# Full three-phase kernel: layernorm, MoE and convolution front end; per-channel state recurrence as block Toeplitz products; output projection, with hand-placed semaphores

A Trainium2 kernel in raw Bass, reviewed for correctness before it was run.

## The reference

~~~python
import numpy as np
import jax
import jax.numpy as jnp
def _softmax(x, axis=-1):
    return jax.nn.softmax(x, axis=axis)
def _gelu(x):
    return jax.nn.gelu(x, approximate=True)
def _silu(x):
    return jax.nn.silu(x)
def _sigmoid(x):
    return jax.nn.sigmoid(x)
def _layernorm(x, axis=-1, eps=1e-05):
    m = jnp.mean(x, axis=axis, keepdims=True)
    v = jnp.var(x, axis=axis, keepdims=True)
    return (x - m) / jnp.sqrt(v + eps)
def _scatter_add(tgt, idx, src, axis=0):
    return tgt.at[idx].add(src)
def _segment_sum(src, seg, n):
    return jax.ops.segment_sum(src, seg, n)
kernel_name = 'mk_prb_d1_jaxref_r4_4bfa24'
def setup_inputs(seed: int=0):
    np.random.seed(seed)
    _w = jnp.asarray
    def _L0_attn_setup():
        import jax, jax.numpy as jnp
        import numpy as np
        D_MODEL = 256
        EXP = 2
        D_IN = D_MODEL * EXP
        D_STATE = 16
        CONV_D = 4
        BATCH = 4
        SEQ = 512
        def _rmsnorm(x, w, eps=1e-06):
            return x * jax.lax.rsqrt(jnp.mean(x * x, axis=-1, keepdims=True) + eps) * w
        key = jax.random.key(seed)
        ks = jax.random.split(key, 8)
        sd = 1.0 / np.sqrt(D_MODEL)
        sdi = 1.0 / np.sqrt(D_IN)
        return {'x': jax.random.normal(ks[0], (BATCH, SEQ, D_MODEL), jnp.float32), 'norm_w': jnp.ones((D_MODEL,), jnp.float32), 'Win': jax.random.normal(ks[1], (D_MODEL, D_IN), jnp.float32) * sd, 'b_in': jnp.zeros((D_IN,), jnp.float32), 'conv_w': jax.random.normal(ks[2], (D_IN, 1, CONV_D), jnp.float32) * 0.5, 'conv_b': jnp.zeros((D_IN,), jnp.float32), 'A': jax.random.normal(ks[3], (D_IN, D_STATE, D_STATE), jnp.float32) * 0.1, 'Bm': jax.random.normal(ks[4], (D_IN, D_STATE, 1), jnp.float32), 'Cm': jax.random.normal(ks[5], (D_IN, 1, D_STATE), jnp.float32), 'Wout': jax.random.normal(ks[6], (D_IN, D_MODEL), jnp.float32) * sdi, 'b_out': jnp.zeros((D_MODEL,), jnp.float32)}
    _L0_attn_in = _L0_attn_setup()
    def _L0_ffn_setup():
        import jax, jax.numpy as jnp
        import numpy as np
        TOP_K = 2
        key = jax.random.key(seed)
        ks = jax.random.split(key, 8)
        B, S, D = (2, 512, 256)
        N_r, N_s = (16, 2)
        u = jax.random.normal(ks[0], (B, S, D), dtype=jnp.float32)
        centroids = jax.random.normal(ks[1], (N_r, D), dtype=jnp.float32)
        expert_biases = jnp.zeros((N_r,), dtype=jnp.float32)
        Wr = jax.random.normal(ks[2], (N_r, D, D), dtype=jnp.float32) * (1.0 / np.sqrt(D))
        br = jax.random.normal(ks[3], (N_r, D), dtype=jnp.float32) * 0.01
        Ws = jax.random.normal(ks[4], (N_s, D, D), dtype=jnp.float32) * (1.0 / np.sqrt(D))
        bs = jax.random.normal(ks[5], (N_s, D), dtype=jnp.float32) * 0.01
        return {'u': u, 'centroids': centroids, 'expert_biases': expert_biases, 'Wr': Wr, 'br': br, 'Ws': Ws, 'bs': bs}
    _L0_ffn_in = _L0_ffn_setup()
    _d = {'L0_attn_x': _L0_attn_in['x'], 'L0_attn_norm_w': _L0_attn_in['norm_w'], 'L0_attn_Win': _L0_attn_in['Win'], 'L0_attn_b_in': _L0_attn_in['b_in'], 'L0_attn_conv_w': _L0_attn_in['conv_w'], 'L0_attn_conv_b': _L0_attn_in['conv_b'], 'L0_attn_A': _L0_attn_in['A'], 'L0_attn_Bm': _L0_attn_in['Bm'], 'L0_attn_Cm': _L0_attn_in['Cm'], 'L0_attn_Wout': _L0_attn_in['Wout'], 'L0_attn_b_out': _L0_attn_in['b_out'], 'L0_ffn_centroids': _L0_ffn_in['centroids'], 'L0_ffn_expert_biases': _L0_ffn_in['expert_biases'], 'L0_ffn_Wr': _L0_ffn_in['Wr'], 'L0_ffn_br': _L0_ffn_in['br'], 'L0_ffn_Ws': _L0_ffn_in['Ws'], 'L0_ffn_bs': _L0_ffn_in['bs']}
    _x0 = _d['L0_attn_x']
    _d['L0_attn_x'] = jax.random.normal(jax.random.fold_in(jax.random.key(seed), 1), (8, 1024, 256), dtype=_x0.dtype)
    del _x0
    return _d
def reference(L0_attn_x, L0_attn_norm_w, L0_attn_Win, L0_attn_b_in, L0_attn_conv_w, L0_attn_conv_b, L0_attn_A, L0_attn_Bm, L0_attn_Cm, L0_attn_Wout, L0_attn_b_out, L0_ffn_centroids, L0_ffn_expert_biases, L0_ffn_Wr, L0_ffn_br, L0_ffn_Ws, L0_ffn_bs):
    def _L0_attn_ref(x, norm_w, Win, b_in, conv_w, conv_b, A, Bm, Cm, Wout, b_out):
        import jax, jax.numpy as jnp
        import numpy as np
        D_MODEL = 256
        EXP = 2
        D_IN = D_MODEL * EXP
        D_STATE = 16
        CONV_D = 4
        BATCH = 4
        SEQ = 512
        def _rmsnorm(x, w, eps=1e-06):
            return x * jax.lax.rsqrt(jnp.mean(x * x, axis=-1, keepdims=True) + eps) * w
        res = x
        h = _rmsnorm(x, norm_w)
        u = h @ Win + b_in
        u = u.transpose(0, 2, 1)
        u = jax.lax.conv_general_dilated(u, conv_w, window_strides=(1,), padding=[(CONV_D - 1, 0)], feature_group_count=D_IN, dimension_numbers=('NCH', 'OIH', 'NCH')) + conv_b[None, :, None]
        u = u.transpose(0, 2, 1)
        Bv = Bm[:, :, 0]
        Cv = Cm[:, 0, :]
        def step(hc, u_t):
            hc = jnp.einsum('bdr,drs->bds', hc, A) + u_t[:, :, None] * Bv[None]
            y = jnp.einsum('bds,ds->bd', hc, Cv)
            return (hc, y)
        h0 = jnp.zeros((x.shape[0], D_IN, D_STATE), u.dtype)
        _, ys = jax.lax.scan(step, h0, u.transpose(1, 0, 2))
        y = ys.transpose(1, 0, 2)
        return y @ Wout + b_out + res
    def _L0_ffn_ref(u, centroids, expert_biases, Wr, br, Ws, bs):
        import jax, jax.numpy as jnp
        import numpy as np
        TOP_K = 2
        N_r = centroids.shape[0]
        N_s = Ws.shape[0]
        raw_scores = jnp.einsum('bsd,ed->bse', u, centroids)
        s = jax.nn.softmax(raw_scores + expert_biases, axis=-1)
        topk_vals, topk_idx = jax.lax.top_k(s, TOP_K)
        g_topk = jnp.sum(jax.nn.one_hot(topk_idx, N_r, dtype=s.dtype) * topk_vals[..., None], axis=-2)
        xe = jnp.einsum('bsd,eod->bseo', u, Wr) + br
        routed = jnp.einsum('bse,bseo->bso', g_topk, xe)
        shared = (jnp.einsum('bsd,eod->bso', u, Ws) + jnp.sum(bs, axis=0)) / N_s
        return u + routed + shared
    x = L0_attn_x
    xn = _layernorm(x, axis=-1)
    x = x + _L0_attn_ref(xn, L0_attn_norm_w, L0_attn_Win, L0_attn_b_in, L0_attn_conv_w, L0_attn_conv_b, L0_attn_A, L0_attn_Bm, L0_attn_Cm, L0_attn_Wout, L0_attn_b_out) + _L0_ffn_ref(xn, L0_ffn_centroids, L0_ffn_expert_biases, L0_ffn_Wr, L0_ffn_br, L0_ffn_Ws, L0_ffn_bs)
    return x
_drawn_inputs = setup_inputs
def setup_inputs(seed=0):
    import zlib
    import numpy as np
    out = dict(_drawn_inputs(seed))
    spreads = {'L0_attn_norm_w': (1.0, 0.2),
     'L0_attn_b_in': (0.0, 0.1),
     'L0_attn_conv_b': (0.0, 0.1),
     'L0_attn_b_out': (0.0, 0.474),
     'L0_ffn_expert_biases': (0.0, 2.0)}
    factors = {'L0_ffn_br': 33.845, 'L0_ffn_bs': 47.955}
    for name, (base, spread) in spreads.items():
        noise = np.random.default_rng([zlib.crc32(name.encode()), seed]).standard_normal(out[name].shape)
        drawn = base * np.exp(spread * noise) if base else spread * noise
        out[name] = jnp.asarray(drawn.astype(out[name].dtype))
    for name, factor in factors.items():
        out[name] = (out[name] * factor).astype(out[name].dtype)
    return out
~~~

## The kernel

A first version; none has passed the check yet.

The kernel computes layernorm, a state-space branch and a top-2 mixture of experts over 8192 tokens, and sums them with the residual. Phase 1 runs a software pipeline over 64 token tiles: while one tile's expert pairs accumulate, the next tile is normalised, transposed, projected, gated and convolved. Phase 2 replaces the sequential scan by matrix powers built through doubling, a Toeplitz table in DRAM and a short recurrence over 128-token chunks. Phase 3 projects the result through `Wout` and adds the stored partial sums.

~~~python
import numpy as np
import concourse.bass as bass
from concourse import mybir
from contextlib import ExitStack
F32 = mybir.dt.float32
U32 = mybir.dt.uint32
ALU = mybir.AluOpType
ACT = mybir.ActivationFunctionType
AX = mybir.AxisListType
P = 128
BATCH, SEQ, D = 8, 1024, 256
DIN, NST, TAPS = 512, 16, 4
NE, NSH, TOPK = 16, 2, 2
NTOK = BATCH * SEQ
NT = NTOK // P
NCH = SEQ // P
KD = D // P
KI = DIN // P
CG = P // NST
NG = DIN // CG
GB = 4
NB = NG // GB
CB = CG * GB
HALO = TAPS - 1
PAIRS = NE // 2
LEVELS = 7
TROWS = 2 * P - 1
def wait_apart(eng, sem, value, constants, count):
    if not isinstance(value, int):
        value = eng.snap(value)
    eng.wait_ge(constants, count)
    eng.wait_ge(sem, value)
def phase1(nc, t, U, partial):
    ctx = ExitStack()
    with ctx:
        def sb(name, shape, dt=F32):
            return ctx.enter_context(nc.sbuf_tensor(name, shape, dt))
        def pb(name, shape, dt=F32):
            return ctx.enter_context(nc.psum_tensor(name, shape, dt))
        def sem(name):
            return ctx.enter_context(nc.semaphore(name))
        W = sb("W", [P, KD, NE * D])
        WS = sb("WS", [P, KD, D])
        WSraw = sb("WSraw", [P, KD, NSH, D])
        WIN = sb("WIN", [P, KD, DIN])
        CT = sb("CT", [P, KD, NE])
        normw = sb("normw", [P, KD])
        bin_ = sb("bin_", [P, KI])
        convw = sb("convw", [P, KI, TAPS])
        convb = sb("convb", [P, KI])
        ebias = sb("ebias", [P, NE])
        BR = sb("BR", [NE + 1, D])
        brow = sb("brow", [1, NSH + 1, D])
        ident = sb("ident", [P, P])
        iota = sb("iota", [P, NE])
        keep = sb("keep", [P, NT])
        mhalf = sb("mhalf", [P, 1])
        epsln = sb("epsln", [P, 1])
        epsrms = sb("epsrms", [P, 1])
        X = sb("X", [P, 2, D])
        bn = sb("bn", [P, 2, 6])
        mv = sb("mv", [P, 2, 2])
        veps = sb("veps", [P, 2])
        rstd = sb("rstd", [P, 2])
        msq = sb("msq", [P, 2])
        msqe = sb("msqe", [P, 2])
        rrms = sb("rrms", [P, 2])
        XH = sb("XH", [P, 2, 2, D])
        XT = sb("XT", [P, 2, 2 * KD, P])
        acc = sb("acc", [P, 2, D])
        uT = sb("uT", [P, 2, KI, HALO + P])
        vT = sb("vT", [P, KI, P])
        sc = sb("sc", [P, NE])
        scm = sb("scm", [P, NE])
        smax = sb("smax", [P, 1])
        ex = sb("ex", [P, NE])
        esum = sb("esum", [P, 1])
        rsum = sb("rsum", [P, 1])
        pr = sb("pr", [P, NE])
        top8 = sb("top8", [P, 8])
        idx8 = sb("idx8", [P, 8], U32)
        idxf = sb("idxf", [P, 8])
        gate1 = sb("gate1", [P, NE])
        gate2 = sb("gate2", [P, NE])
        gate = sb("gate", [P, 2, NE + 1])
        gT = sb("gT", [NE + 1, P])
        psX = pb("psX", [P, 2 * KD, P])
        psU = pb("psU", [P, KI, P])
        psV = pb("psV", [P, KI, P])
        psG = pb("psG", [P, 512])
        psS = pb("psS", [P, 512])
        psF = [pb(f"psF{n}", [P, 2, D]) for n in range(2)]
        s_const = sem("p1_const_loaded")
        s_w = sem("p1_weights_loaded")
        s_prep = sem("p1_weights_prepared")
        s_x = [sem(f"p1_x_loaded{q}") for q in range(2)]
        s_bn = sem("p1_bn_stats")
        s_mv = sem("p1_mean_var")
        s_pool = sem("p1_pool_steps")
        s_rstd = sem("p1_rstd")
        s_rrms = sem("p1_rrms")
        s_xn = sem("p1_xn")
        s_h = sem("p1_h")
        s_r0 = sem("p1_residual")
        s_psX = sem("p1_transposed")
        s_XT = sem("p1_XT")
        s_psU = sem("p1_projected")
        s_u = sem("p1_u")
        s_conv = sem("p1_conv_steps")
        s_halo = sem("p1_halo")
        s_psV = sem("p1_v_transposed")
        s_U = sem("p1_U_written")
        s_psG = sem("p1_scores")
        s_gs = sem("p1_gate_steps")
        s_scm = sem("p1_scores_shifted")
        s_ex = sem("p1_exp")
        s_gate = sem("p1_gate")
        s_gTps = sem("p1_gate_transposed")
        s_gT = sem("p1_gT")
        s_psS = sem("p1_shared")
        s_psF = sem("p1_expert_pair")
        s_free = sem("p1_expert_bank_free")
        s_acc = sem("p1_accumulated")
        s_st = [sem(f"p1_partial_stored{q}") for q in range(2)]
        NCONST = 11
        GSTEPS = 8
        xs, rs = t["x"], partial
        block = ctx.enter_context(nc.Block())
        @block.sync
        def _(sp):
            for dst, src in ((CT[:], t["cT"]), (normw[:], t["normw"]), (bin_[:], t["b_in"]),
                             (convw[:], t["conv_w"]), (convb[:], t["conv_b"]), (ebias[:], t["ebias"]),
                             (BR[1:NE + 1, :], t["br"]), (brow[:, 0:NSH, :], t["bs"]),
                             (brow[:, NSH, :], t["b_out"]), (ident[:], t["ident"]), (iota[:], t["iota"])):
                sp.dma_start(dst, src).then_inc(s_const, 16)
            def load(i, n, q, steady):
                if steady:
                    wait_apart(sp, s_r0, i - 1, s_const, 16 * NCONST)
                sp.dma_start(X[:, q, :], xs[bass.ts(i, P), :]).then_inc(s_x[q], 16)
            def store(i, q):
                wait_apart(sp, s_acc, (NE + 1) * (i + 1), s_const, 16 * NCONST)
                sp.dma_start(rs[bass.ts(i, P), :], acc[:, q, :]).then_inc(s_st[q], 16)
            load(0, 0, 0, False)
            sp.dma_start(WIN[:], t["win"]).then_inc(s_w, 16)
            sp.dma_start(WSraw[:], t["ws"]).then_inc(s_w, 16)
            sp.dma_start(keep[:], t["keep"]).then_inc(s_w, 16)
            load(1, 0, 1, False)
            for e in range(4):
                n = NE * D // 4
                sp.dma_start(W[:, :, e * n:(e + 1) * n], t["wr"][:, :, e * n:(e + 1) * n]).then_inc(s_w, 16)
            with sp.Fori(0, NT // 2 - 1) as p:
                for q in range(2):
                    load(2 * p + 2 + q, p + 1, q, True)
                    store(2 * p + q, q)
            for q in range(2):
                store(NT - 2 + q, q)
            for q in range(2):
                sp.wait_ge(s_st[q], 16 * (NT // 2))
        @block.gpsimd
        def _(pool):
            nc.gpsimd.memset(epsln[:], 1e-5)
            nc.gpsimd.memset(epsrms[:], 1e-6)
            nc.gpsimd.memset(mhalf[:], -0.5).then_inc(s_pool, 1)
            pool.wait_ge(s_pool, 1)
            def stats(i, q):
                pool.wait_ge(s_mv, i + 1)
                if not isinstance(i, int) or i >= 2:
                    pool.wait_ge(s_h, i - 1)
                nc.gpsimd.tensor_tensor(veps[:, q:q + 1], mv[:, q, 1:2], epsln[:], ALU.add).then_inc(s_pool, 1)
                pool.wait_ge(s_pool, 4 * i + 2)
                nc.gpsimd.tensor_tensor(rstd[:, q:q + 1], veps[:, q:q + 1], mhalf[:], ALU.pow).then_inc(s_rstd, 1)
                pool.wait_ge(s_rstd, i + 1)
                nc.gpsimd.tensor_tensor(msq[:, q:q + 1], rstd[:, q:q + 1], rstd[:, q:q + 1], ALU.mult).then_inc(s_pool, 1)
                pool.wait_ge(s_pool, 4 * i + 3)
                nc.gpsimd.tensor_tensor(msqe[:, q:q + 1], msq[:, q:q + 1], mv[:, q, 1:2], ALU.mult).then_inc(s_pool, 1)
                pool.wait_ge(s_pool, 4 * i + 4)
                nc.gpsimd.tensor_tensor(veps[:, q:q + 1], msqe[:, q:q + 1], epsrms[:], ALU.add).then_inc(s_pool, 1)
                pool.wait_ge(s_pool, 4 * i + 5)
                nc.gpsimd.tensor_tensor(rrms[:, q:q + 1], veps[:, q:q + 1], mhalf[:], ALU.pow).then_inc(s_rrms, 1)
            stats(0, 0)
            stats(1, 1)
            with pool.Fori(1, NT // 2) as p:
                stats(2 * p, 0)
                stats(2 * p + 1, 1)
        @block.scalar
        def _(act):
            act.wait_ge(s_const, 16 * NCONST)
            def front(i, q):
                act.wait_ge(s_psX, i + 1)
                nc.scalar.activation(XT[:, q, :, :], psX[:], ACT.Copy).then_inc(s_XT, 1)
                act.wait_ge(s_psU, i + 1)
                act.wait_ge(s_halo, i + 1)
                for j in range(KI):
                    last = nc.scalar.activation(uT[:, q, j, HALO:HALO + P], psU[:, j, :], ACT.Identity,
                                                bias=bin_[:, j:j + 1])
                last.then_inc(s_u, 1)
                act.wait_ge(s_scm, i + 1)
                nc.scalar.activation(ex[:], scm[:], ACT.Exp, accum_out=esum[:]).then_inc(s_ex, 1)
                act.wait_ge(s_psV, i + 1)
                nc.scalar.activation(U[:, i, :], psV[:].rearrange("p a b -> p (a b)"), ACT.Copy).then_inc(s_U, 1)
                act.wait_ge(s_gTps, i + 1)
                nc.scalar.activation(gT[:], psG[0:NE + 1, 0:P], ACT.Copy).then_inc(s_gT, 1)
            front(0, 0)
            front(1, 1)
            with act.Fori(1, NT // 2) as p:
                front(2 * p, 0)
                front(2 * p + 1, 1)
        @block.tensor
        def _(pe):
            pe.wait_ge(s_const, 16 * NCONST)
            pe.wait_ge(s_prep, 1)
            def transposes(i, q):
                pe.wait_ge(s_h, i + 1)
                pe.wait_ge(s_XT, i)
                for j in range(2 * KD):
                    last = nc.tensor.transpose(psX[:, j, :], XH[:, q, j // KD, (j % KD) * P:(j % KD + 1) * P],
                                               ident[:])
                last.then_inc(s_psX, 1)
            def project(i, q):
                pe.wait_ge(s_XT, i + 1)
                pe.wait_ge(s_u, i)
                for j in range(KI):
                    for k in range(KD):
                        last = nc.tensor.matmul(psU[:, j, :], WIN[:, k, j * P:(j + 1) * P], XT[:, q, KD + k, :],
                                                start=(k == 0), stop=(k == KD - 1))
                last.then_inc(s_psU, 1)
                pe.wait_ge(s_gT, i)
                for k in range(KD):
                    last = nc.tensor.matmul(psG[:, 0:NE], XT[:, q, k, :], CT[:, k, :],
                                            start=(k == 0), stop=(k == KD - 1))
                last.then_inc(s_psG, 1)
            def turn(i, q):
                pe.wait_ge(s_conv, 16 * (i + 1))
                pe.wait_ge(s_U, i)
                for j in range(KI):
                    last = nc.tensor.transpose(psV[:, j, :], vT[:, j, :], ident[:])
                last.then_inc(s_psV, 1)
                pe.wait_ge(s_gate, i + 1)
                nc.tensor.transpose(psG[0:NE + 1, 0:P], gate[:, q, :], ident[:]).then_inc(s_gTps, 1)
            def pair(i, q, e):
                pe.wait_ge(s_free, PAIRS * i + e + 1)
                for k in range(KD):
                    last = nc.tensor.matmul(psF[e % 2][:].rearrange("p a b -> p (a b)"), XT[:, q, k, :],
                                            W[:, k, e * 2 * D:(e + 1) * 2 * D], start=(k == 0), stop=(k == KD - 1))
                last.then_inc(s_psF, 1)
            def shared(i, q):
                pe.wait_ge(s_acc, (NE + 1) * i)
                pe.wait_ge(s_gT, i + 1)
                for k in range(KD):
                    nc.tensor.matmul(psS[:, 0:D], XT[:, q, k, :], WS[:, k, :], start=(k == 0), stop=False)
                nc.tensor.matmul(psS[:, 0:D], gT[:], BR[:], start=False, stop=True).then_inc(s_psS, 1)
            def main(i, q, nxt):
                if nxt is not None:
                    transposes(*nxt)
                shared(i, q)
                for e in range(PAIRS):
                    pair(i, q, e)
                    if nxt is not None and e == 1:
                        project(*nxt)
                    if nxt is not None and e == PAIRS - 2:
                        turn(*nxt)
            transposes(0, 0)
            project(0, 0)
            turn(0, 0)
            pe.wait_ge(s_w, 16 * 7)
            with pe.Fori(0, NT // 2 - 1) as p:
                main(2 * p, 0, (2 * p + 1, 1))
                main(2 * p + 1, 1, (2 * p + 2, 0))
            main(NT - 2, 0, (NT - 1, 1))
            main(NT - 1, 1, None)
        @block.vector
        def _(dve):
            dve.wait_ge(s_const, 16 * NCONST)
            dve.wait_ge(s_w, 16 * 3)
            nc.vector.tensor_tensor(brow[:, 0, :], brow[:, 0, :], brow[:, 1, :], ALU.add).then_inc(s_gs, 1)
            for k in range(KD):
                nc.vector.tensor_scalar(WIN[:, k, :], WIN[:, k, :], normw[:, k:k + 1], None, ALU.mult)
            nc.vector.tensor_tensor(WS[:], WSraw[:, :, 0, :], WSraw[:, :, 1, :], ALU.add).then_inc(s_gs, 1)
            nc.vector.memset(uT[:, 0, :, 0:HALO], 0.0).then_inc(s_halo, 1)
            dve.wait_ge(s_gs, 2)
            nc.vector.tensor_scalar(WS[:], WS[:], 1.0 / NSH, None, ALU.mult)
            nc.vector.scalar_tensor_tensor(BR[0:1, :], brow[:, 0, :], 1.0 / NSH, brow[:, NSH, :],
                                           ALU.mult, ALU.add)
            nc.vector.memset(gate[:, :, 0:1], 1.0).then_inc(s_prep, 1)
            dve.sem_inc(s_free, 2)
            def norm(i, q, n):
                dve.wait_ge(s_x[q], 16 * n)
                nc.vector.bn_stats(bn[:, q, :], X[:, q, :]).then_inc(s_bn, 1)
                wait_apart(dve, s_bn, i + 1, s_const, 16 * NCONST)
                nc.vector.bn_aggr(mv[:, q, :], bn[:, q, :]).then_inc(s_mv, 1)
            def apply(i, q):
                dve.wait_ge(s_mv, i + 1)
                dve.wait_ge(s_rstd, i + 1)
                nc.vector.tensor_scalar(XH[:, q, 0, :], X[:, q, :], mv[:, q, 0:1], rstd[:, q:q + 1],
                                        ALU.subtract, ALU.mult).then_inc(s_xn, 1)
                dve.wait_ge(s_xn, i + 1)
                dve.wait_ge(s_rrms, i + 1)
                nc.vector.tensor_scalar(XH[:, q, 1, :], XH[:, q, 0, :], rrms[:, q:q + 1], None,
                                        ALU.mult).then_inc(s_h, 1)
            def residual(i, q):
                dve.wait_ge(s_st[q], 16 * ((i - q) // 2) if isinstance(i, int) else 8 * (i - q))
                nc.vector.scalar_tensor_tensor(acc[:, q, :], XH[:, q, 0, :], 2.0, X[:, q, :],
                                               ALU.mult, ALU.add).then_inc(s_r0, 1)
            def scores(i, q):
                b = GSTEPS * i + 2
                dve.wait_ge(s_psG, i + 1)
                nc.vector.tensor_tensor(sc[:], psG[:, 0:NE], ebias[:], ALU.add).then_inc(s_gs, 1)
                dve.wait_ge(s_gs, b + 1)
                nc.vector.reduce_max(smax[:], sc[:], AX.X).then_inc(s_gs, 1)
                dve.wait_ge(s_gs, b + 2)
                nc.vector.tensor_scalar(scm[:], sc[:], smax[:], None, ALU.subtract).then_inc(s_scm, 1)
            def gates(i, q):
                b = GSTEPS * i + 4
                dve.wait_ge(s_ex, i + 1)
                nc.vector.reciprocal(rsum[:], esum[:]).then_inc(s_gs, 1)
                dve.wait_ge(s_gs, b + 1)
                nc.vector.tensor_scalar(pr[:], ex[:], rsum[:], None, ALU.mult).then_inc(s_gs, 1)
                wait_apart(dve, s_gs, b + 2, s_const, 16 * NCONST)
                nc.vector.max(top8[:], pr[:]).then_inc(s_gs, 1)
                wait_apart(dve, s_gs, b + 3, s_const, 16 * NCONST)
                nc.vector.max_index(idx8[:], top8[:], pr[:]).then_inc(s_gs, 1)
                dve.wait_ge(s_gs, b + 4)
                nc.vector.tensor_copy(idxf[:], idx8[:]).then_inc(s_gs, 1)
                dve.wait_ge(s_gs, b + 5)
                nc.vector.scalar_tensor_tensor(gate1[:], iota[:], idxf[:, 0:1], pr[:], ALU.is_equal, ALU.mult)
                nc.vector.scalar_tensor_tensor(gate2[:], iota[:], idxf[:, 1:2], pr[:], ALU.is_equal,
                                               ALU.mult).then_inc(s_gs, 1)
                dve.wait_ge(s_gs, b + 6)
                nc.vector.tensor_tensor(gate[:, q, 1:NE + 1], gate1[:], gate2[:], ALU.add).then_inc(s_gate, 1)
            def conv(i, q, nxt_halo):
                dve.wait_ge(s_u, i + 1)
                if not isinstance(i, int) or i >= 1:
                    dve.wait_ge(s_psV, i)
                for k in range(TAPS):
                    for j in range(KI):
                        src, w = uT[:, q, j, k:k + P], convw[:, j, k:k + 1]
                        if k == 0:
                            op = nc.vector.tensor_scalar(vT[:, j, :], src, w, convb[:, j:j + 1], ALU.mult, ALU.add)
                        else:
                            dve.wait_ge(s_conv, 16 * i + 4 * (k - 1) + j + 1)
                            op = nc.vector.scalar_tensor_tensor(vT[:, j, :], src, w, vT[:, j, :], ALU.mult, ALU.add)
                        op.then_inc(s_conv, 1)
                if nxt_halo is not None:
                    nc.vector.tensor_scalar(uT[:, 1 - q, :, 0:HALO], uT[:, q, :, P:P + HALO],
                                            keep[:, nxt_halo], None, ALU.mult).then_inc(s_halo, 1)
            def experts(i, q, pairs):
                for e in pairs:
                    dve.wait_ge(s_psF, PAIRS * i + e + 1)
                    for a in range(2):
                        n = (NE + 1) * i + 2 * e + a + 1
                        dve.wait_ge(s_acc, n)
                        op = nc.vector.scalar_tensor_tensor(
                            acc[:, q, :], psF[e % 2][:, a, :], gate[:, q, 1 + 2 * e + a:2 + 2 * e + a],
                            acc[:, q, :], ALU.mult, ALU.add).then_inc(s_acc, 1)
                    dve.wait_ge(s_acc, n + 1)
                    dve.sem_inc(s_free, 1)
            def main(i, q, nxt):
                if nxt is not None:
                    ni, nq, n = nxt
                    norm(ni, nq, n)
                dve.wait_ge(s_psS, i + 1)
                dve.wait_ge(s_r0, i + 1)
                nc.vector.tensor_tensor(acc[:, q, :], psS[:, 0:D], acc[:, q, :], ALU.add).then_inc(s_acc, 1)
                if nxt is not None:
                    apply(ni, nq)
                experts(i, q, (0, 1))
                if nxt is not None:
                    residual(ni, nq)
                experts(i, q, (2,))
                if nxt is not None:
                    scores(ni, nq)
                experts(i, q, (3,))
                if nxt is not None:
                    gates(ni, nq)
                experts(i, q, (4,))
                if nxt is not None:
                    conv(ni, nq, None if isinstance(ni, int) and ni == NT - 1 else
                         (slice(ni + 1, ni + 2) if isinstance(ni, int) else bass.ds(ni + 1, 1)))
                experts(i, q, (5, 6, 7))
            norm(0, 0, 1)
            apply(0, 0)
            residual(0, 0)
            scores(0, 0)
            gates(0, 0)
            conv(0, 0, slice(1, 2))
            with dve.Fori(0, NT // 2 - 1) as p:
                main(2 * p, 0, (2 * p + 1, 1, p + 1))
                main(2 * p + 1, 1, (2 * p + 2, 0, p + 2))
            main(NT - 2, 0, (NT - 1, 1, NT // 2))
            main(NT - 1, 1, None)
def phase2(nc, t, U, table):
    ctx = ExitStack()
    with ctx:
        def sb(name, shape, dt=F32):
            return ctx.enter_context(nc.sbuf_tensor(name, shape, dt))
        def pb(name, shape, dt=F32):
            return ctx.enter_context(nc.psum_tensor(name, shape, dt))
        def sem(name):
            return ctx.enter_context(nc.semaphore(name))
        A1 = sb("A1", [P, NG, NST])
        A1T = sb("A1T", [P, NG, NST])
        Bv = sb("Bv", [P, NG])
        Cv = sb("Cv", [P, NG])
        own = sb("own", [P, CG])
        ident = sb("ident2", [P, P])
        zero = sb("zero", [NG, (P - 1) * CG])
        Dm = sb("Dm", [P, GB, P])
        DTm = sb("DTm", [P, GB, P])
        D128 = sb("D128", [P, 2, GB, P])
        XR = sb("XR", [P, GB, P + NST])
        YR = sb("YR", [P, 2, GB, P + 1 + NST])
        Bblk = sb("Bblk", [P, GB, CG])
        KT = sb("KT", [P, GB, CG])
        QG = sb("QG", [P, 2, GB, P])
        TO = sb("TO", [P, GB, P, CG])
        US = sb("US", [P, CB, NT])
        QS = sb("QS", [NT, GB, P])
        q0 = sb("q0", [P, GB, BATCH, NCH])
        H = sb("H", [P, GB, BATCH, NCH])
        HM = sb("HM", [P, 2, CG, NT])
        psA = pb("psA", [P, GB, P])
        psB = pb("psB", [P, GB, P])
        psK = pb("psK", [P, GB, P])
        psQ = pb("psQ", [NT, GB, P])
        psR = pb("psR", [P, GB, NT])
        psT = [pb(f"psT{n}", [P, CG, NT]) for n in range(2)]
        s_c = sem("p2_const")
        s_zero = sem("p2_zero")
        s_tz = sem("p2_table_zeroed")
        s_init = sem("p2_block_start")
        s_initd = sem("p2_block_start_diagonal")
        s_y1 = sem("p2_first_step")
        s_y1c = sem("p2_first_step_copied")
        s_lev = sem("p2_level_done")
        s_cp = sem("p2_level_copied")
        s_dg = sem("p2_level_diagonal")
        s_dgt = sem("p2_level_diagonal_t")
        s_psK = sem("p2_impulse")
        s_KT = sem("p2_impulse_copied")
        s_kst = sem("p2_impulse_stored")
        s_qgp = sem("p2_qg_transposed")
        s_QG = sem("p2_QG")
        s_TO = sem("p2_toeplitz")
        s_US = sem("p2_US")
        s_psQ = sem("p2_state_input")
        s_QS = sem("p2_state_input_copied")
        s_qT = sem("p2_state_input_turned")
        s_q0 = sem("p2_q0")
        s_rec = sem("p2_recurrence")
        s_H = sem("p2_state")
        s_HM = sem("p2_state_spread")
        s_T = sem("p2_chunk_out")
        s_Uo = sem("p2_out_written")
        to_elem = CG
        block = ctx.enter_context(nc.Block())
        NCONST = 6
        @block.sync
        def _(sp):
            for dst, src in ((A1[:], t["A"]), (A1T[:], t["AT"]), (Bv[:], t["B"]), (Cv[:], t["C"]),
                             (own[:], t["own"]), (ident[:], t["ident"])):
                sp.dma_start(dst, src).then_inc(s_c, 16)
            sp.wait_ge(s_zero, 1)
            sp.dma_start(bass.AP(table, P * CG, [[TROWS * CG, NG], [1, (P - 1) * CG]]), zero[:]).then_inc(s_tz, 16)
            sp.wait_ge(s_tz, 16)
            def put(k):
                wait_apart(sp, s_KT, k + 1, s_c, 16 * NCONST)
                sp.dma_start(bass.AP(table, k * (GB * TROWS * CG), [[CG, P], [TROWS * CG, GB], [1, CG]]),
                             KT[:]).then_inc(s_kst, 16)
            def get(k):
                sp.wait_ge(s_kst, 16 * (k + 1))
                wait_apart(sp, s_T, GB * k, s_c, 16 * NCONST)
                for j in range(GB):
                    sp.dma_start(TO[:, j, :, :], bass.AP(table, k * (GB * TROWS * CG) + j * TROWS * CG,
                                                         [[CG, P], [1, P * CG]])).then_inc(s_TO, 16)
            put(0)
            get(0)
            with sp.Fori(1, NB) as k:
                put(k)
                get(k)
            sp.wait_ge(s_TO, 16 * GB * NB)
        def spread(eng, out, compact, j):
            return eng.tensor_tensor(out[:, j, :].rearrange("p (c s) -> p c s", c=CG),
                                     compact.unsqueeze(1).to_broadcast([P, CG, NST]),
                                     own[:].unsqueeze(2).to_broadcast([P, CG, NST]), ALU.mult)
        @block.gpsimd
        def _(pool):
            nc.gpsimd.memset(zero[:], 0.0).then_inc(s_zero, 1)
            pool.wait_ge(s_c, 16 * NCONST)
            def prep(k):
                pool.wait_ge(s_lev, LEVELS * k)
                for j in range(GB):
                    last = spread(nc.gpsimd, DTm, A1T[:, k * GB + j, :], j)
                last.then_inc(s_initd, 1)
            def level(k, n):
                if n == LEVELS - 1:
                    return
                pool.wait_ge(s_cp, LEVELS * k + n + 1)
                for j in range(GB):
                    last = spread(nc.gpsimd, DTm, XR[:, j, P:P + NST], j)
                last.then_inc(s_dgt, 1)
            def gather(k):
                pool.wait_ge(s_psQ, k)
                pool.wait_ge(s_T, GB * k)
                src = U[:, :, bass.ds(k * CB, CB)] if not isinstance(k, int) else U[:, :, k * CB:(k + 1) * CB]
                nc.gpsimd.tensor_copy(US[:], src.rearrange("p n d -> p d n")).then_inc(s_US, 1)
            def mask(k, j):
                if not isinstance(k, int) or GB * k + j >= 2:
                    pool.wait_ge(s_T, GB * k + j - 1)
                nc.gpsimd.tensor_tensor(HM[:, j % 2, :, :],
                                        H[:, j, :, :].rearrange("p b c -> p (b c)").unsqueeze(1).to_broadcast([P, CG, NT]),
                                        own[:].unsqueeze(2).to_broadcast([P, CG, NT]), ALU.mult).then_inc(s_HM, 1)
            prep(0)
            for n in range(LEVELS):
                level(0, n)
            gather(0)
            def body(k, more):
                if more:
                    prep(k + 1)
                    for n in range(LEVELS):
                        level(k + 1, n)
                pool.wait_ge(s_H, NCH * (k + 1))
                for j in range(GB):
                    mask(k, j)
                if more:
                    gather(k + 1)
            body(0, True)
            with pool.Fori(1, NB - 1) as k:
                body(k, True)
            body(NB - 1, False)
        @block.tensor
        def _(pe):
            pe.wait_ge(s_c, 16 * NCONST)
            def first(k, q):
                pe.wait_ge(s_init, k + 1)
                pe.wait_ge(s_initd, k + 1)
                for j in range(GB):
                    last = nc.tensor.matmul(psB[:, j, 0:1], DTm[:, j, :], YR[:, q, j, P:P + 1], start=True, stop=True)
                last.then_inc(s_y1, 1)
            def level(k, q, n):
                m = 1 << n
                if n == 0:
                    pe.wait_ge(s_y1c, k + 1)
                else:
                    pe.wait_ge(s_dg, LEVELS * k + n)
                    pe.wait_ge(s_dgt, (LEVELS - 1) * k + n)
                for j in range(GB):
                    nc.tensor.matmul(psA[:, j, 0:m + NST], Dm[:, j, :], XR[:, j, P - m:P + NST], start=True, stop=True)
                for j in range(GB):
                    last = nc.tensor.matmul(psB[:, j, 0:m + 1 + NST],
                                            DTm[:, j, :], YR[:, q, j, P - m:P + 1 + NST], start=True, stop=True)
                last.then_inc(s_lev, 1)
            def finish(k, q):
                pe.wait_ge(s_cp, LEVELS * (k + 1))
                pe.wait_ge(s_QG, k)
                for j in range(GB):
                    last = nc.tensor.matmul(psK[:, j, 0:CG], YR[:, q, j, 1:P + 1], Bblk[:, j, :], start=True, stop=True)
                last.then_inc(s_psK, 1)
                pe.wait_ge(s_KT, k + 1)
                for j in range(GB):
                    last = nc.tensor.transpose(psK[:, j, :], XR[:, j, 0:P], ident[:])
                last.then_inc(s_qgp, 1)
            def state_input(k, q):
                pe.wait_ge(s_US, k + 1)
                pe.wait_ge(s_QG, k + 1)
                pe.wait_ge(s_QS, k)
                for c in range(CB):
                    j, e = c // CG, c % CG
                    last = nc.tensor.matmul(psQ[:, j, e * NST:(e + 1) * NST], US[:, c, :],
                                            QG[:, q, j, e * NST:(e + 1) * NST], start=True, stop=True)
                last.then_inc(s_psQ, 1)
                wait_apart(pe, s_QS, k + 1, s_c, 16 * NCONST)
                for j in range(GB):
                    last = nc.tensor.transpose(psR[:, j, :], QS[:, j, :], ident[0:NT, 0:NT])
                last.then_inc(s_qT, 1)
            def step(k, q, c):
                pe.wait_ge(s_H, NCH * k + c + 1)
                if c == 0:
                    pe.wait_ge(s_q0, k + 1)
                for j in range(GB):
                    last = nc.tensor.matmul(psR[:, j, 0:BATCH], D128[:, q, j, :], H[:, j, :, c], start=True, stop=True)
                last.then_inc(s_rec, 1)
            def outputs(k, q, j):
                n = GB * k + j
                if not isinstance(k, int) or n >= 2:
                    pe.wait_ge(s_Uo, n - 1)
                if j == 0:
                    pe.wait_ge(s_TO, 16 * GB * (k + 1))
                for e in range(CG):
                    nc.tensor.matmul(psT[j % 2][:, e, :], TO[:, j, :, e], US[:, j * CG + e, :],
                                     start=(e == 0), stop=False, skip_group_check=True)
                pe.wait_ge(s_HM, n + 1)
                nc.tensor.matmul(psT[j % 2][:].rearrange("p e n -> p (e n)"), YR[:, q, j, 0:P],
                                 HM[:, j % 2, :, :].rearrange("p e n -> p (e n)"),
                                 start=False, stop=True, skip_group_check=True).then_inc(s_T, 1)
            def body(k, q, more):
                if more:
                    first(k + 1, 1 - q)
                state_input(k, q)
                for c in range(LEVELS):
                    if more:
                        level(k + 1, 1 - q, c)
                    step(k, q, c)
                if more:
                    finish(k + 1, 1 - q)
                for j in range(GB):
                    outputs(k, q, j)
            first(0, 0)
            for n in range(LEVELS):
                level(0, 0, n)
            finish(0, 0)
            body(0, 0, True)
            with pe.Fori(0, NB // 2 - 1) as h:
                body(2 * h + 1, 1, True)
                body(2 * h + 2, 0, True)
            body(NB - 1, 1, False)
        @block.vector
        def _(dve):
            dve.wait_ge(s_c, 16 * NCONST)
            def start(k, q):
                g = slice(GB * k, GB * (k + 1)) if isinstance(k, int) else bass.ds(GB * k, GB)
                dve.wait_ge(s_qgp, k)
                if not isinstance(k, int) or k >= 2:
                    dve.wait_ge(s_T, GB * (k - 1))
                nc.vector.tensor_copy(XR[:, :, P - 1], Bv[:, g])
                nc.vector.tensor_copy(XR[:, :, P:P + NST], A1T[:, g, :])
                nc.vector.tensor_copy(YR[:, q, :, P], Cv[:, g])
                nc.vector.tensor_copy(YR[:, q, :, P + 1:P + 1 + NST], A1[:, g, :])
                for j in range(GB):
                    gj = GB * k + j
                    spread(nc.vector, Dm, A1[:, gj, :], j)
                    last = nc.vector.tensor_tensor(Bblk[:, j, :], own[:],
                                                   Bv[:, gj:gj + 1].to_broadcast([P, CG]) if isinstance(k, int)
                                                   else Bv[:, bass.ds(gj, 1)].to_broadcast([P, CG]), ALU.mult)
                last.then_inc(s_init, 1)
            def first(k, q):
                dve.wait_ge(s_y1, k + 1)
                nc.vector.tensor_copy(YR[:, q, :, P - 1], psB[:, :, 0]).then_inc(s_y1c, 1)
            def level(k, q, n):
                m = 1 << n
                dve.wait_ge(s_lev, LEVELS * k + n + 1)
                nc.vector.tensor_copy(XR[:, :, P - 2 * m:P - m], psA[:, :, 0:m])
                nc.vector.tensor_copy(XR[:, :, P:P + NST], psA[:, :, m:m + NST])
                nc.vector.tensor_copy(YR[:, q, :, P + 1:P + 1 + NST], psB[:, :, m + 1:m + 1 + NST])
                nc.vector.tensor_copy(YR[:, q, :, P - 2 * m:P - m], psB[:, :, 0:m]).then_inc(s_cp, 1)
                dve.wait_ge(s_cp, LEVELS * k + n + 1)
                for j in range(GB):
                    last = spread(nc.vector, Dm if n < LEVELS - 1 else D128[:, q, :, :],
                                  YR[:, q, j, P + 1:P + 1 + NST], j)
                last.then_inc(s_dg, 1)
            def seed(k, q):
                dve.wait_ge(s_q0, k + 1)
                nc.vector.tensor_copy(H[:, :, :, 1], q0[:, :, :, 0]).then_inc(s_H, 1)
            def step(k, q, c):
                dve.wait_ge(s_rec, LEVELS * k + c + 1)
                nc.vector.tensor_tensor(H[:, :, :, c + 1], psR[:, :, 0:BATCH], q0[:, :, :, c], ALU.add).then_inc(s_H, 1)
            start(0, 0)
            first(0, 0)
            for n in range(LEVELS):
                level(0, 0, n)
            def body(k, q, more):
                if more:
                    start(k + 1, 1 - q)
                    first(k + 1, 1 - q)
                dve.wait_ge(s_HM, GB * k)
                nc.vector.memset(H[:, :, :, 0], 0.0).then_inc(s_H, 1)
                for c in range(LEVELS):
                    if more:
                        level(k + 1, 1 - q, c)
                    step(k, q, c)
            body(0, 0, True)
            with dve.Fori(0, NB // 2 - 1) as h:
                body(2 * h + 1, 1, True)
                body(2 * h + 2, 0, True)
            body(NB - 1, 1, False)
        @block.scalar
        def _(act):
            def finish(k, q):
                act.wait_ge(s_psK, k + 1)
                act.wait_ge(s_kst, 16 * k)
                nc.scalar.activation(KT[:], psK[:, :, 0:CG], ACT.Copy).then_inc(s_KT, 1)
                act.wait_ge(s_qgp, k + 1)
                nc.scalar.activation(QG[:, q, :, :], psK[:], ACT.Copy).then_inc(s_QG, 1)
            def body(k, q, more):
                act.wait_ge(s_psQ, k + 1)
                nc.scalar.activation(QS[:], psQ[:], ACT.Copy).then_inc(s_QS, 1)
                act.wait_ge(s_qT, k + 1)
                nc.scalar.activation(q0[:].rearrange("p j b c -> p j (b c)"), psR[:], ACT.Copy).then_inc(s_q0, 1)
                if more:
                    finish(k + 1, 1 - q)
                for j in range(GB):
                    act.wait_ge(s_T, GB * k + j + 1)
                    d0 = CB * k + CG * j
                    dst = U[:, :, d0:d0 + CG] if isinstance(k, int) else U[:, :, bass.ds(d0, CG)]
                    nc.scalar.activation(dst.rearrange("p n e -> p e n"), psT[j % 2][:], ACT.Copy).then_inc(s_Uo, 1)
            finish(0, 0)
            body(0, 0, True)
            with act.Fori(0, NB // 2 - 1) as h:
                body(2 * h + 1, 1, True)
                body(2 * h + 2, 0, True)
            body(NB - 1, 1, False)
def phase3(nc, t, U, partial, out):
    ctx = ExitStack()
    with ctx:
        def sb(name, shape, dt=F32):
            return ctx.enter_context(nc.sbuf_tensor(name, shape, dt))
        def pb(name, shape, dt=F32):
            return ctx.enter_context(nc.psum_tensor(name, shape, dt))
        def sem(name):
            return ctx.enter_context(nc.semaphore(name))
        NBUF = 4
        WO = sb("WO", [P, KI, D])
        ident = sb("ident3", [P, P])
        Y = sb("Y", [P, 2, DIN])
        YT = sb("YT", [P, 2, KI, P])
        R = sb("R", [P, NBUF, D])
        O = sb("O", [P, NBUF, D])
        psY = [pb(f"psY{n}", [P, KI, P]) for n in range(2)]
        psO = [pb(f"psO{n}", [P, 512]) for n in range(2)]
        s_c = sem("p3_const")
        s_Y = sem("p3_y_staged")
        s_psY = sem("p3_y_transposed")
        s_YT = sem("p3_YT")
        s_psO = sem("p3_projected")
        s_O = sem("p3_summed")
        s_R = [sem(f"p3_partial_loaded{n}") for n in range(NBUF)]
        s_out = [sem(f"p3_stored{n}") for n in range(NBUF)]
        block = ctx.enter_context(nc.Block())
        @block.sync
        def _(sp):
            sp.dma_start(WO[:], t["wout"]).then_inc(s_c, 16)
            sp.dma_start(ident[:], t["ident"]).then_inc(s_c, 16)
            sp.wait_ge(s_c, 32)
            for q in range(NBUF):
                sp.dma_start(R[:, q, :], partial[bass.ts(q, P), :]).then_inc(s_R[q], 16)
            with sp.Fori(1, NT // NBUF) as p:
                for q in range(NBUF):
                    i = NBUF * p + q
                    wait_apart(sp, s_O, i - NBUF + 1, s_c, 32)
                    sp.dma_start(R[:, q, :], partial[bass.ts(i, P), :]).then_inc(s_R[q], 16)
        @block.gpsimd
        def _(pool):
            def stage(i, q):
                if not isinstance(i, int) or i >= 2:
                    pool.wait_ge(s_psY, i - 1)
                nc.gpsimd.tensor_copy(Y[:, q, :], U[:, i, :]).then_inc(s_Y, 1)
            stage(0, 0)
            stage(1, 1)
            with pool.Fori(1, NT // 2) as p:
                stage(2 * p, 0)
                stage(2 * p + 1, 1)
        @block.tensor
        def _(pe):
            pe.wait_ge(s_c, 32)
            def turn(i, q):
                pe.wait_ge(s_Y, i + 1)
                if not isinstance(i, int) or i >= 2:
                    pe.wait_ge(s_YT, i - 1)
                for j in range(KI):
                    last = nc.tensor.transpose(psY[q][:, j, :], Y[:, q, j * P:(j + 1) * P], ident[:])
                last.then_inc(s_psY, 1)
            def project(i, q):
                pe.wait_ge(s_YT, i + 1)
                if not isinstance(i, int) or i >= 2:
                    pe.wait_ge(s_O, i - 1)
                for j in range(KI):
                    last = nc.tensor.matmul(psO[q][:, 0:D], YT[:, q, j, :], WO[:, j, :], start=(j == 0), stop=(j == KI - 1))
                last.then_inc(s_psO, 1)
            turn(0, 0)
            turn(1, 1)
            project(0, 0)
            with pe.Fori(1, NT // 2) as p:
                turn(2 * p, 0)
                project(2 * p - 1, 1)
                turn(2 * p + 1, 1)
                project(2 * p, 0)
            project(NT - 1, 1)
        @block.scalar
        def _(act):
            def copy(i, q):
                act.wait_ge(s_psY, i + 1)
                if not isinstance(i, int) or i >= 2:
                    act.wait_ge(s_psO, i - 1)
                nc.scalar.activation(YT[:, q, :, ::-1], psY[q][:], ACT.Copy).then_inc(s_YT, 1)
            def store(i, q):
                act.wait_ge(s_O, i + 1)
                act.dma_start(out[bass.ts(i, P), :], O[:, q, :]).then_inc(s_out[q], 16)
            copy(0, 0)
            copy(1, 1)
            copy(2, 0)
            copy(3, 1)
            with act.Fori(1, NT // NBUF) as p:
                for q in range(NBUF):
                    copy(NBUF * p + q, q % 2)
                    store(NBUF * p + q - NBUF, q)
            for q in range(NBUF):
                store(NT - NBUF + q, q)
            for q in range(NBUF):
                act.wait_ge(s_out[q], 16 * (NT // NBUF))
        @block.vector
        def _(dve):
            def add(i, q, n):
                dve.wait_ge(s_psO, i + 1)
                dve.wait_ge(s_R[q], 16 * n + 16)
                dve.wait_ge(s_out[q], 16 * n)
                nc.vector.tensor_tensor(O[:, q, :], psO[q % 2][:, 0:D], R[:, q, :], ALU.add).then_inc(s_O, 1)
            with dve.Fori(0, NT // NBUF) as p:
                for q in range(NBUF):
                    add(NBUF * p + q, q, p)
def program(nc, t, out):
    partial = nc.dram_tensor("partial", [NTOK, D], F32, kind="Internal")
    table = nc.dram_tensor("responses", [NG, TROWS, CG], F32, kind="Internal")
    with nc.sbuf_tensor("U", [P, NT, DIN], F32) as U:
        phase1(nc, t, U, partial)
        phase2(nc, t, U, table)
        phase3(nc, t, U, partial, out)
def kernel(L0_attn_x, L0_attn_norm_w, L0_attn_Win, L0_attn_b_in, L0_attn_conv_w, L0_attn_conv_b, L0_attn_A,
           L0_attn_Bm, L0_attn_Cm, L0_attn_Wout, L0_attn_b_out, L0_ffn_centroids, L0_ffn_expert_biases,
           L0_ffn_Wr, L0_ffn_br, L0_ffn_Ws, L0_ffn_bs):
    import concourse.bacc as bacc
    from concourse.bass_utils import run_bass_kernel_spmd
    def a(v):
        return np.asarray(v)
    def blocks(v, k):
        v = a(v)
        return v.reshape((k, P) + v.shape[1:]).swapaxes(0, 1)
    A = a(L0_attn_A)
    arrays = {
        "x": a(L0_attn_x).reshape(NTOK, D),
        "normw": blocks(L0_attn_norm_w, KD),
        "win": blocks(L0_attn_Win, KD),
        "b_in": blocks(L0_attn_b_in, KI),
        "conv_w": blocks(a(L0_attn_conv_w)[:, 0, :], KI),
        "conv_b": blocks(L0_attn_conv_b, KI),
        "A": A.reshape(NG, P, NST).transpose(1, 0, 2),
        "AT": A.transpose(0, 2, 1).reshape(NG, P, NST).transpose(1, 0, 2),
        "B": a(L0_attn_Bm).reshape(NG, P).T,
        "C": a(L0_attn_Cm).reshape(NG, P).T,
        "wout": blocks(L0_attn_Wout, KI),
        "b_out": a(L0_attn_b_out).reshape(1, D),
        "cT": blocks(a(L0_ffn_centroids).T, KD),
        "ebias": np.broadcast_to(a(L0_ffn_expert_biases)[None, :], (P, NE)),
        "wr": blocks(a(L0_ffn_Wr).transpose(2, 0, 1).reshape(D, NE * D), KD),
        "br": a(L0_ffn_br),
        "ws": blocks(a(L0_ffn_Ws).transpose(2, 0, 1), KD),
        "bs": a(L0_ffn_bs).reshape(1, NSH, D),
        "ident": np.eye(P, dtype=np.float32),
        "iota": np.tile(np.arange(NE, dtype=np.float32), (P, 1)),
        "keep": np.tile((np.arange(NT) % NCH != 0).astype(np.float32), (P, 1)),
        "own": (np.arange(P)[:, None] // NST == np.arange(CG)[None, :]).astype(np.float32),
    }
    nc = bacc.Bacc("TRN2", target_bir_lowering=False, num_devices=1)
    arrays = {f"in_{n}": np.ascontiguousarray(v) for n, v in arrays.items()}
    t = {n[3:]: nc.dram_tensor(n, v.shape, F32, kind="ExternalInput").ap() for n, v in arrays.items()}
    out = nc.dram_tensor("out_0", (NTOK, D), F32, kind="ExternalOutput").ap()
    program(nc, t, out)
    r = run_bass_kernel_spmd(nc, [arrays], core_ids=[0])
    return r.results[0]["out_0"].reshape(BATCH, SEQ, D)
~~~

## The check

The check is the build for the chip, then a run in the instruction-level simulator with its race detector on. The run must end, and the outputs must be finite and agree with the reference within bounds. The ways it can end:

A. it passes
B. a data race: two accesses to the same memory (SBUF, PSUM or DRAM) that nothing orders, a PSUM bank conflict among them
C. a semaphore race: a wait that different increments can meet, or an increment or clear that is not ordered with a wait and can change what the wait sees
D. deadlock or hang: instructions wait on each other for ever, whether the build finds the cycle, the simulator stops, or the run times out
E. NaN or inf turns up in an output or on the way
F. wrong values: finite, but they differ from the reference by more than the check allows
G. a read of memory that was never written or still holds another tile's data, or an access out of bounds
H. the build refuses the kernel: no space, an operand or instruction that the hardware rules do not allow, or a check of the builder such as low-precision accumulation
I. the chip stops the program with an error

## The review, before the run

**Order of waits between engines, phase 1 (least trust).** In steady state TensorE and VectorE serve tile i and prepare tile i+1, so both must interleave the two tiles in compatible order.

- TensorE `main(i, q, nxt)` runs `transposes(*nxt)` first and `shared(i, q)` second. For the next tile, `pe.wait_ge(s_h, i + 1)` means `s_h >= i + 2`.
- VectorE `main` runs `norm(ni, nq, n)`, then `dve.wait_ge(s_psS, i + 1)`, then the `acc` add. Only after that comes `apply(ni, nq)`, the sole place that increments `s_h`.
- `s_psS` is incremented only by the last matmul of `shared(i, q)`.

With numbers for i = 0: the VectorE prologue calls `apply(0, 0)` once, so `s_h` is 1. `transposes(0, 0)`, `project(0, 0)` and `turn(0, 0)` all pass. TensorE then enters `main(0, 0, (1, 1))` and waits for `s_h >= 2`.

VectorE finishes `conv(0, 0, ...)`, runs `norm(1, 1, 1)` and waits for `s_psS >= 1`. That increment lies behind TensorE's wait, and `s_h = 2` lies behind VectorE's wait. No other engine increments either semaphore, so this is a two-engine cycle on the first trip.

The other engines then stop too. ScalarE waits for `s_psX >= 2`, SP for `s_acc >= 17`, and GpSimd for `s_mv >= 3` after `stats(1, 1)`. Calling `shared` before `transposes`, or `apply` before the `s_psS` wait, would break the cycle.

**What could be reported earlier.**

- `s_w` counts seven DMAs issued without waits between them, yet VectorE uses `dve.wait_ge(s_w, 16 * 3)` to mean that `WIN`, `WSraw` and `keep` have landed. The Trainium skill's "DMA: Bandwidth & Descriptors" says DMAs in flight that share a semaphore can meet such a partial count early, since completion is not FIFO per issuing engine. The `W` pieces could supply some of the 48. A strict detector may flag this before the stall. It needs its own semaphore.
- In phase 2, `psR` is 1 KiB and precedes the two 2 KiB `psT` banks. If PSUM allocation does not round up to a bank, `psT[0]` straddles two. Phases 1 and 3 round up by hand with `[P, 512]`.

**Checked and found safe.**

- Space: `U` takes 128 KiB per partition, phase 1 about 67 KiB more and phase 2 about 64 KiB more. Both fit in about 208 KiB. Phases 1 and 2 declare seven PSUM tensors each, none above 2 KiB.
- `s_pool`: one initial increment and four per tile match waits `4 * i + 2` to `4 * i + 5`.
- `s_gs`: two in the prologue and eight per tile match `GSTEPS * i + 2` and `+ 4`.
- `s_acc`: 17 per tile matches `(NE + 1) * (i + 1)`.
- `s_conv`: 16 per tile. `s_halo` reaches i+1 only after `conv(i - 1)`, so `uT[:, q]` is free for reuse.
- `s_x[q]` and `s_st[q]` have one DMA in flight per slot.
- `psG` is shared by scores and the gate transpose, ordered through `s_psG`, `s_gate`, `s_gTps` and `s_gT`.
- Gate column 0 is one and `BR` row 0 holds the shared and output biases. `2 * xn + x` matches the reference's residuals.
- `rrms` uses `var * rstd²`, and `norm_w` is folded into `WIN`.
- Phase 2: `s_H` gains eight per block, `s_lev` seven and `s_dgt` six, as the waits expect. TensorE and VectorE both take `level` before `step`.
- Phase 3: the `::-1` copy restores token order after the reversed Toeplitz product.

The arithmetic is plausible, but the program cannot get past tile 0 of phase 1.

Chances: A 1%, B 3%, C 18%, D 67%, E 1%, F 1%, G 1%, H 7%, I 1%.
Forecast: D

## The result

The version failed with a semaphore race.

~~~text
SemaphoreRace: DVE (I-602) waits for semaphore $101 p1_weights_loaded >= 48, which can be met by SP (I-64) (incremented it to 16), SP (I-65) (incremented it to 32), SP (I-66) (incremented it to 48) and also by SP (I-69) (incremented it to 80), SP (I-70) (incremented it to 96), SP (I-71) (incremented it to 112): on hardware the wait may pass after either.
~~~

## The repair

A later version passed the same check. Against the failing version:

~~~diff
--- before.py
+++ after.py
@@ -25,11 +25,9 @@
 PAIRS = NE // 2
 LEVELS = 7
 TROWS = 2 * P - 1
-def wait_apart(eng, sem, value, constants, count):
-    if not isinstance(value, int):
-        value = eng.snap(value)
-    eng.wait_ge(constants, count)
+def wait_apart(eng, sem, value, passed):
     eng.wait_ge(sem, value)
+    eng.sem_inc(passed, 1)
 def phase1(nc, t, U, partial):
     ctx = ExitStack()
     with ctx:
@@ -90,8 +88,10 @@
         psG = pb("psG", [P, 512])
         psS = pb("psS", [P, 512])
         psF = [pb(f"psF{n}", [P, 2, D]) for n in range(2)]
+        s_passed = sem("p1_waits_passed")
         s_const = sem("p1_const_loaded")
         s_w = sem("p1_weights_loaded")
+        s_wr = sem("p1_expert_weights_loaded")
         s_prep = sem("p1_weights_prepared")
         s_x = [sem(f"p1_x_loaded{q}") for q in range(2)]
         s_bn = sem("p1_bn_stats")
@@ -135,10 +135,10 @@
                 sp.dma_start(dst, src).then_inc(s_const, 16)
             def load(i, n, q, steady):
                 if steady:
-                    wait_apart(sp, s_r0, i - 1, s_const, 16 * NCONST)
+                    wait_apart(sp, s_r0, i - 1, s_passed)
                 sp.dma_start(X[:, q, :], xs[bass.ts(i, P), :]).then_inc(s_x[q], 16)
             def store(i, q):
-                wait_apart(sp, s_acc, (NE + 1) * (i + 1), s_const, 16 * NCONST)
+                wait_apart(sp, s_acc, (NE + 1) * (i + 1), s_passed)
                 sp.dma_start(rs[bass.ts(i, P), :], acc[:, q, :]).then_inc(s_st[q], 16)
             load(0, 0, 0, False)
             sp.dma_start(WIN[:], t["win"]).then_inc(s_w, 16)
@@ -147,7 +147,7 @@
             load(1, 0, 1, False)
             for e in range(4):
                 n = NE * D // 4
-                sp.dma_start(W[:, :, e * n:(e + 1) * n], t["wr"][:, :, e * n:(e + 1) * n]).then_inc(s_w, 16)
+                sp.dma_start(W[:, :, e * n:(e + 1) * n], t["wr"][:, :, e * n:(e + 1) * n]).then_inc(s_wr, 16)
             with sp.Fori(0, NT // 2 - 1) as p:
                 for q in range(2):
                     load(2 * p + 2 + q, p + 1, q, True)
@@ -250,19 +250,19 @@
                     nc.tensor.matmul(psS[:, 0:D], XT[:, q, k, :], WS[:, k, :], start=(k == 0), stop=False)
                 nc.tensor.matmul(psS[:, 0:D], gT[:], BR[:], start=False, stop=True).then_inc(s_psS, 1)
             def main(i, q, nxt):
-                if nxt is not None:
-                    transposes(*nxt)
                 shared(i, q)
                 for e in range(PAIRS):
                     pair(i, q, e)
-                    if nxt is not None and e == 1:
+                    if nxt is not None and e == 0:
+                        transposes(*nxt)
+                    if nxt is not None and e == 2:
                         project(*nxt)
                     if nxt is not None and e == PAIRS - 2:
                         turn(*nxt)
             transposes(0, 0)
             project(0, 0)
             turn(0, 0)
-            pe.wait_ge(s_w, 16 * 7)
+            pe.wait_ge(s_wr, 16 * 4)
             with pe.Fori(0, NT // 2 - 1) as p:
                 main(2 * p, 0, (2 * p + 1, 1))
                 main(2 * p + 1, 1, (2 * p + 2, 0))
@@ -286,7 +286,7 @@
             def norm(i, q, n):
                 dve.wait_ge(s_x[q], 16 * n)
                 nc.vector.bn_stats(bn[:, q, :], X[:, q, :]).then_inc(s_bn, 1)
-                wait_apart(dve, s_bn, i + 1, s_const, 16 * NCONST)
+                wait_apart(dve, s_bn, i + 1, s_passed)
                 nc.vector.bn_aggr(mv[:, q, :], bn[:, q, :]).then_inc(s_mv, 1)
             def apply(i, q):
                 dve.wait_ge(s_mv, i + 1)
@@ -315,9 +315,9 @@
                 nc.vector.reciprocal(rsum[:], esum[:]).then_inc(s_gs, 1)
                 dve.wait_ge(s_gs, b + 1)
                 nc.vector.tensor_scalar(pr[:], ex[:], rsum[:], None, ALU.mult).then_inc(s_gs, 1)
-                wait_apart(dve, s_gs, b + 2, s_const, 16 * NCONST)
+                wait_apart(dve, s_gs, b + 2, s_passed)
                 nc.vector.max(top8[:], pr[:]).then_inc(s_gs, 1)
-                wait_apart(dve, s_gs, b + 3, s_const, 16 * NCONST)
+                wait_apart(dve, s_gs, b + 3, s_passed)
                 nc.vector.max_index(idx8[:], top8[:], pr[:]).then_inc(s_gs, 1)
                 dve.wait_ge(s_gs, b + 4)
                 nc.vector.tensor_copy(idxf[:], idx8[:]).then_inc(s_gs, 1)
@@ -366,17 +366,17 @@
                 experts(i, q, (0, 1))
                 if nxt is not None:
                     residual(ni, nq)
-                experts(i, q, (2,))
+                experts(i, q, (2, 3))
                 if nxt is not None:
                     scores(ni, nq)
-                experts(i, q, (3,))
+                experts(i, q, (4,))
                 if nxt is not None:
                     gates(ni, nq)
-                experts(i, q, (4,))
+                experts(i, q, (5,))
                 if nxt is not None:
                     conv(ni, nq, None if isinstance(ni, int) and ni == NT - 1 else
                          (slice(ni + 1, ni + 2) if isinstance(ni, int) else bass.ds(ni + 1, 1)))
-                experts(i, q, (5, 6, 7))
+                experts(i, q, (6, 7))
             norm(0, 0, 1)
             apply(0, 0)
             residual(0, 0)
@@ -424,6 +424,7 @@
         psQ = pb("psQ", [NT, GB, P])
         psR = pb("psR", [P, GB, NT])
         psT = [pb(f"psT{n}", [P, CG, NT]) for n in range(2)]
+        s_passed = sem("p2_waits_passed")
         s_c = sem("p2_const")
         s_zero = sem("p2_zero")
         s_tz = sem("p2_table_zeroed")
@@ -463,12 +464,12 @@
             sp.dma_start(bass.AP(table, P * CG, [[TROWS * CG, NG], [1, (P - 1) * CG]]), zero[:]).then_inc(s_tz, 16)
             sp.wait_ge(s_tz, 16)
             def put(k):
-                wait_apart(sp, s_KT, k + 1, s_c, 16 * NCONST)
+                wait_apart(sp, s_KT, k + 1, s_passed)
                 sp.dma_start(bass.AP(table, k * (GB * TROWS * CG), [[CG, P], [TROWS * CG, GB], [1, CG]]),
                              KT[:]).then_inc(s_kst, 16)
             def get(k):
-                sp.wait_ge(s_kst, 16 * (k + 1))
-                wait_apart(sp, s_T, GB * k, s_c, 16 * NCONST)
+                wait_apart(sp, s_kst, 16 * (k + 1), s_passed)
+                wait_apart(sp, s_T, GB * k, s_passed)
                 for j in range(GB):
                     sp.dma_start(TO[:, j, :, :], bass.AP(table, k * (GB * TROWS * CG) + j * TROWS * CG,
                                                          [[CG, P], [1, P * CG]])).then_inc(s_TO, 16)
@@ -568,7 +569,7 @@
                     last = nc.tensor.matmul(psQ[:, j, e * NST:(e + 1) * NST], US[:, c, :],
                                             QG[:, q, j, e * NST:(e + 1) * NST], start=True, stop=True)
                 last.then_inc(s_psQ, 1)
-                wait_apart(pe, s_QS, k + 1, s_c, 16 * NCONST)
+                wait_apart(pe, s_QS, k + 1, s_passed)
                 for j in range(GB):
                     last = nc.tensor.transpose(psR[:, j, :], QS[:, j, :], ident[0:NT, 0:NT])
                 last.then_inc(s_qT, 1)
@@ -716,6 +717,7 @@
         O = sb("O", [P, NBUF, D])
         psY = [pb(f"psY{n}", [P, KI, P]) for n in range(2)]
         psO = [pb(f"psO{n}", [P, 512]) for n in range(2)]
+        s_passed = sem("p3_waits_passed")
         s_c = sem("p3_const")
         s_Y = sem("p3_y_staged")
         s_psY = sem("p3_y_transposed")
@@ -735,7 +737,7 @@
             with sp.Fori(1, NT // NBUF) as p:
                 for q in range(NBUF):
                     i = NBUF * p + q
-                    wait_apart(sp, s_O, i - NBUF + 1, s_c, 32)
+                    wait_apart(sp, s_O, i - NBUF + 1, s_passed)
                     sp.dma_start(R[:, q, :], partial[bass.ts(i, P), :]).then_inc(s_R[q], 16)
         @block.gpsimd
         def _(pool):
~~~

## Why

**The lines.** SP starts three transfers on one semaphore: `sp.dma_start(WIN[:], t["win"]).then_inc(s_w, 16)`, then the same for `WSraw` and `keep`. After `load(1, 0, 1, False)` it starts four pieces of `W`, again with `.then_inc(s_w, 16)`. SP waits for none of the seven before issuing the next, so all can be in flight together. Their total is 7 × 16 = 112.

VectorE waits for a part of that total: `dve.wait_ge(s_w, 16 * 3)`. It then scales `WIN`, adds the halves of `WSraw`, and later uses `keep` in the halo step. The wait is meant to say that those three have landed. The number 48 does not say which transfers supplied it.

**The message.** It lists I-64, I-65 and I-66, which bring the count to 16, 32 and 48. By code order these are `WIN`, `WSraw` and `keep`. It then lists I-69, I-70 and I-71, which bring it to 80, 96 and 112. The step to 64 lies between and is by code order the first `W` piece, so the three listed are the other pieces. Any three of the seven completions amount to 48. The "and also by" states that the intended three are not the only ones that can meet the wait. Why the tool leaves out the increment to 64 is not shown.

**What removes it.** The repair adds `s_wr` and changes the `W` pieces to `.then_inc(s_wr, 16)`. Now `s_w` has three increments, and `16 * 3` is its full total, reached only when `WIN`, `WSraw` and `keep` have all landed. `pe.wait_ge(s_w, 16 * 7)` becomes `pe.wait_ge(s_wr, 16 * 4)`, again a full total. This is a cure: the partial count no longer exists.

**What has nothing to do with this message.**

- `transposes(*nxt)` moves behind `shared(i, q)` and pair 0, `project` moves from `e == 1` to `e == 2`, and VectorE's expert groups shift. By reading, this cures a separate deadlock. TensorE's order was prologue, then `main(0, 0, (1, 1))` with `transposes` before `shared`. VectorE's order was `apply(0, 0)`, then in its `main` the wait `dve.wait_ge(s_psS, i + 1)` before the next `apply`. So on the first trip TensorE waits for `s_h >= 2`, which VectorE raises only after `s_psS >= 1`. TensorE raises that only in `shared`, behind its own wait. No run shown reported this stall, and the failing version with only the `s_wr` change was not run.
- `wait_apart` now waits and then increments a new `s_passed`, where it first waited on the constants. It never touched `s_w`. In phase 2 the plain wait on `s_kst` in `get` becomes such a call too. Whether the check needed these changes is not settled, because the passing run contains all of them together.

The smallest part of the repair that answers the message is `s_wr` with its one wait (not run alone). By the reading above it would have left the deadlock.

## On a chip

The fault could do harm on a chip: the Trainium skill's page "DMA: Bandwidth & Descriptors" says that each engine adds its share on its own and that a partial count over several transfers in flight can pass before an earlier one has landed, seen on trn2 as stale partitions. If each transfer here uses all 16 engines, seven fast engines with seven shares each give 49, so the wait for 48 could pass while nine engines still owe rows of `WIN`, which VectorE would then scale too early. No chip run of this kernel is shown.

## The review in hindsight

The review named the cause but chose another letter. It quoted `dve.wait_ge(s_w, 16 * 3)`, said "The `W` pieces could supply some of the 48", and even gave the repair: "It needs its own semaphore." It then treated the point as a side risk: "A strict detector may flag this before the stall."

What went unchecked was which of the two faults the program reaches first. The code answers that for the simulated run. The wait on `s_w` is the second line of the VectorE block. TensorE cannot reach `transposes(1, 1)` without `pe.wait_ge(s_prep, 1)`, and VectorE raises `s_prep` only after that wait. So any run that gets to the deadlock has already executed the racing wait. With the race detector on and the skill page calling the partial count unsafe, C should have stood ahead of D.

The deadlock reasoning holds by reading, and the repair puts `shared` before `transposes` among its other moves, though no run shows the stall. The doubt about `psT` straddling a bank was not borne out: the passing version keeps those allocations.

## What to carry to other kernels

For every semaphore that several DMAs raise, add up the increments that have already landed and all those that can be in flight when a wait is met. If the wait's value is below that total, it does not by itself say which of the transfers in flight have landed; give each group that is waited for separately its own semaphore. When two faults are found, place both in program order: a wait that every path to the deadlock must pass can be reported first.
